# A change to a kernel

A Trainium2 kernel in raw Bass for eight cores. Each change is traced through the code before it is run; then its result is given, and at the end why.

## The inputs

The reference program's inputs, by name, type and shape, before any split over the cores:

~~~text
L0_attn_x: float32 [8, 512, 128]
L0_attn_w_qkv: float32 [384, 128]
L0_attn_w_proj: float32 [128, 128]
L0_attn_b_proj: float32 [128]
L0_ffn_Wr: float32 [128, 8]
L0_ffn_br: float32 [8]
L0_ffn_W1: float32 [8, 128, 128]
L0_ffn_b1: float32 [8, 128]
L0_ffn_W2: float32 [8, 128, 128]
L0_ffn_b2: float32 [8, 128]
L1_attn_Wq: float32 [128, 128]
L1_attn_bq: float32 [128]
L1_attn_Wk: float32 [128, 128]
L1_attn_bk: float32 [128]
L1_attn_Wv: float32 [128, 128]
L1_attn_bv: float32 [128]
L1_attn_Wo: float32 [128, 128]
L1_attn_bo: float32 [128]
L1_ffn_w_gate: float32 [352, 128]
L1_ffn_w_up: float32 [352, 128]
L1_ffn_w_down: float32 [128, 352]
~~~

## The kernel

This version passes the check below. Parts that the changes do not touch are left out, as marked.

~~~python
from contextlib import ExitStack
import concourse.bass as bass
from concourse import mybir
CORES = 8
P = 128
T, D = 512, 128
NT = T // P
H, DH = 16, 8
HG = 4
G = H // HG
E = 8
CAP = CORES * T // E
I = 352
IP = 384
IC = IP // P
BLOCK = 16
U = H * NT
LAG = 26
PVLAG = 2
LAST_LAG, LAST_PVLAG = 16, 8
HALF = T // 2
PAIR = 2
S_RING, RING = 2, 3
P_RING = 4
ROWS = 64
# ... lines 26 to 35 left out
EPS = 1e-5
# ... lines 37 to 41 left out
X = mybir.AxisListType.X
OWN, LAST = 0, CORES
UNITS = range(CORES + 1)
START = [n * U for n in range(CORES)] + [(CORES + 3) * U]
ATTENTION = [(at + 16 * g, (kind, g)) for g in range(G) for at, kind in ((15, "negsplit"), (19, "neg"))]
ATTENTION += [(at + 16 * (WITH * f + WITH - 1), (kind, f)) for f in range(G // WITH) for at, kind in (
# ... lines 48 to 54 stand in the diff
] + [(-33 + 7 * g, ("rows", g)) for g in range(G)]
PREPARE_BESIDE = [
    (-66, ("load",)), (-60, ("stats", 0)), (-58, ("ln", 0)), (-44, ("xT", 0)), (-36, ("q",)), (-32, ("qsplit",)),
    (-32, ("k",)), (-27, ("ksplit",)), (-14, ("xb",)), (-4, ("v",)),
# ... lines 59 to 66 left out
EXPERTS = [(130, ("gate",)), (132, ("xg",)), (138, ("maskT",)), (138, ("xgT",))]
EXPERTS += [(U * (2 + e // 4) + (12, 24, 44, 52)[e % 4], ("h", e)) for e in range(E)]
YSTEP = {(t, a): U * 4 + (12, 24, 44, 52)[2 * t + a] if t < 2 else (LAST - 1) * U + 101
         for t in range(NT) for a in range(2)}
EXPERTS += [(at, ("y", *n)) for n, at in YSTEP.items()]
# ... lines 72 to 89 stand in the diff
WARM = {
    OWN: [(-57, ("warm", 12, "consts")), (-23, ("warm", 16, "v"))],
    LAST - 1: [(99, ("warm", 5, "turned")), (112, ("warm", 4, "rstd2")), (114, ("warm", 3, "xn2")),
# ... lines 93 to 100 stand in the diff
def pieces_of(unit):
    if unit == OWN + 1:
        return sorted([(-START[unit] - 32, ("load",))] + ATTENTION + PREPARE_BESIDE[1:] + ROUTE_BESIDE,
                      key=lambda s: s[0])
    return ((ATTENTION_LAST if unit == LAST else ATTENTION)
            + (PREPARE_LAST + GATED if unit == LAST else PREPARE if unit == OWN else PREPARE_BESIDE)
            + ([] if unit == LAST else ROUTE_OWN if unit == OWN else ROUTE if unit == LAST - 1 else ROUTE_BESIDE)
            + (EXPERTS + LATER if unit == OWN else []) + (WEIGHTS if unit == LAST - 1 else []) + WARM.get(unit, []))
SCHEDULE = sorted(((START[unit] + at, piece, unit) for unit in UNITS for at, piece in pieces_of(unit)),
                  key=lambda s: s[0])
STEPS = range(SCHEDULE[0][0], SCHEDULE[-1][0] + 1)
# ... lines 112 to 118 stand in the diff
    for unit in UNITS:
        if 0 <= step - lag - START[unit] < U:
            return unit, step - lag - START[unit]
    return None
def turned_at(step):
    for unit in UNITS:
# ... lines 125 to 134 left out
    for unit in UNITS:
# ... lines 136 to 145 left out
def banks():
    of, turn, wide = {}, 0, 0
    for step in STEPS:
# ... lines 149 to 153 left out
        for piece, unit in AT_STEP[step]:
            if piece[0] in FILLING:
                if tile_at(step, 0):
                    of[piece, unit] = turn % RING
                    turn += 1
                elif turned_at(step):
                    of[piece, unit] = RING + wide % (BANKS - RING)
                    wide += 1
                else:
                    of[piece, unit] = wide % BANKS
# ... lines 164 to 170 stand in the diff
    if _piece[0] == "ln" and _last:
        XN_READER[_piece, _unit] = _last
    if _piece[0] == "xT":
# ... lines 174 to 189 left out
        if piece[0] not in ("proj", "logits") or tile_at(at, 0) is None:
# ... lines 191 to 201 left out
def ordinals():
    n, of = {}, {}
# ... lines 204 to 206 left out
    for step in STEPS:
# ... lines 208 to 213 left out
        for unit, block, cols in columns_at(step):
            if cols.stop == T:
                event("block", unit, block)
        for piece, unit in AT_STEP[step]:
# ... lines 218 to 226 left out
def upto(kind, *at):
    return ORDINAL[(kind,) + at] + 1
def times(piece, unit):
    return ORDINAL[("piece", piece), unit] + 1
def fills(piece, unit):
    return ORDINAL[("fill", BANK[piece, unit]), piece, unit] + 1
def two_layers(nc, x, wq0, wk0, wv0, wp0, bp0, wr, br, w1, b1, w2, b2,
               wq1, bq1, wk1, bk1, wv1, bv1, wo1, bo1, wg, wu, wd, earlier, out):
    with ExitStack() as ctx:
        def sb(name, shape, dt=F32):
            return ctx.enter_context(nc.sbuf_tensor(name, shape, dt))
        def sem(name):
            return ctx.enter_context(nc.semaphore(name))
        ident = sb("ident", [P, P])
        identb = sb("identb", [P, P], BF16)
        upto_here = sb("upto_here", [P, P], BF16)
        before = sb("before", [P, P], BF16)
        onesb = sb("onesb", [P, P], BF16)
        iota8 = sb("iota8", [P, NT, E], I32)
        power = sb("power", [P, NT])
# ... lines 247 to 252 left out
        wo = [sb(f"wo{l}", [P, P]) for l in range(2)]
        bo = [sb(f"bo{l}", [P, P]) for l in range(2)]
# ... lines 255 to 268 left out
        wamax, wscale, wrec = (sb(f"w{n}", [P, 3, IP // BLOCK]) for n in ("amax", "scale", "rec"))
# ... lines 270 to 282 left out
        oT = sb("oT", [P, T])
# ... lines 284 to 290 left out
        xb = [sb(f"xb{s}", [P, NT, D]) for s in range(2)]
        stats = sb("stats", [P, NT, 6])
        moments = sb("moments", [P, 4, NT, 2])
        var_eps = sb("var_eps", [P, 4, NT])
        rstd = sb("rstd", [P, 4, NT])
        xc = xq = sb("xc", [P, NT, D])
        xg = sb("xg", [P, NT, D])
        xgT = sb("xgT", [P, T])
        xn = sb("xn", [P, NT, D])
        xT = sb("xT", [P, T])
# ... lines 301 to 324 left out
        xamax, xscale, xrec = (sb(f"x{n}", [P, NT * D // BLOCK]) for n in ("amax", "scale", "rec"))
        free = prob[:].rearrange("p b h t -> p (b h t)")
        silu2, hm, y_out, hq = (free[:, at:at + n * w].rearrange("p (n w) -> p n w", n=n)
                                for at, n, w in ((0, NT, I), (NT * I, NT, I), (2 * NT * I, NT, D),
# ... lines 329 to 334 stand in the diff
        raw, wval, wmagic = (sb(name, [P, 3, IP])[:] for name in ("raw", "wval", "wmagic"))
        wgrid = wval
        def bank(name, *n):
            return ctx.enter_context(nc.psum_tensor(name, [P, *n, T], F32))
        ps_s = [bank(f"ps_s{n}", PAIR) for n in range(S_RING)]
        ps_pv = bank("ps_pv")
        ps_side = [bank(f"ps_ring{n}")[:] for n in range(RING)]
# ... lines 342 to 350 left out
        weights_in = [sem(f"weights_in{n}") for n in range(2)]
# ... lines 352 to 364 left out
        oT_ready = sem("oT_ready")
        stats_ready = sem("stats_ready")
# ... lines 367 to 374 left out
        copied = [sem(f"copied{n}") for n in range(BANKS)]
        var_ready = sem("var_ready")
        rstd_ready = [sem(f"rstd_ready{n}") for n in range(4)]
        xn_ready = [sem(f"xn_ready{n}") for n in range(4)]
# ... lines 379 to 381 left out
        xb_ready = sem("xb_ready")
        shifted_ready = sem("shifted_ready")
        expl_ready = sem("expl_ready")
        mask_ready = sem("mask_ready")
# ... lines 386 to 391 stand in the diff
        xq_ready = sem("xq_ready")
        tanh_ready = sem("tanh_ready")
# ... lines 394 to 400 left out
        hq_padded = sem("hq_padded")
        stored = sem("stored")
        SCALE = (float(DH) ** -0.5, float(D) ** -0.5)
# ... lines 404 to 406 left out
        loads = [[(dst[:], src) for dst, src in of] for of in (
# ... lines 408 to 428 left out
        def bcast(m, n):
            return m.unsqueeze(len(m.shape)).to_broadcast(list(m.shape) + [n])
        def blocks(m, d):
            return m.rearrange("p t (b k) -> p t b k", k=BLOCK)
        def wait_copied(engine, piece, unit):
            engine.wait_ge(copied[BANK[piece, unit]], fills(piece, unit))
        def wait_filled(engine, piece, unit):
            engine.wait_ge(filled[BANK[piece, unit]], fills(piece, unit))
# ... lines 437 to 456 left out
        def split_in_three(engine, op, part, src, rest, done, first=True):
# ... lines 458 to 467 left out
        def round_to_grid(engine, op, val, magic):
            op.tensor_tensor(val, val, magic, ALU.add)
            engine.drain()
            op.tensor_tensor(val, val, magic, ALU.subtract)
            engine.drain()
        def elementwise(engine, op, step, piece, unit):
# ... lines 474 to 477 left out
            if kind == "ln":
# ... lines 479 to 484 left out
                else:
# ... lines 486 to 488 left out
                    last = op.tensor_tensor(xn[:], xc[:], bcast(rstd[:, n, :], D), ALU.mult)
                last.then_inc(xn_ready[n], 1)
            if kind in ("qsplit", "ksplit"):
                j = "qk".index(kind[0])
                if unit == OWN:
                    engine.wait_ge(parts_ready[j], 1)
                    bank = BANK[(kind[0],), unit]
# ... lines 496 to 505 left out
            if kind == "xb":
                if unit == 0:
                    engine.wait_ge(bo_in, 16)
                if unit == LAST:
                    engine.wait_ge(weights_in[1], 16 * len(loads[1]))
                if unit >= 2:
                    wait_copied(engine, ("proj",), unit - 2)
                layer = layer_of(unit)
                op.tensor_tensor(xb[unit % 2][:], norm_of(layer, unit)[:],
                                 bo[layer][:].unsqueeze(1).to_broadcast([P, NT, D]), ALU.add)\
                  .then_inc(xb_ready, 1)
# ... lines 517 to 532 stand in the diff
                engine.wait_ge(hrec_ready, piece[1] + 1)
                op.tensor_tensor(blocks(hid[:, ts, :], I), blocks(hid[:, ts, :], I), bcast(hrec[:, ts, :], BLOCK),
                                 ALU.mult).then_inc(hv_ready, 1)
            if kind == "fmh":
                ts = slice(2 * piece[1], 2 * piece[1] + 2)
                engine.wait_ge(hm_ready, piece[1] + 1)
                round_to_grid(engine, op, hid[:, ts, :], hm[:, ts, :])
                for t in range(ts.start, ts.stop):
                    op.tensor_tensor(blocks(hq[:, t:t + 1, 0:I], I), blocks(hid[:, t:t + 1, :], I),
                                     bcast(hscale[:, t:t + 1, :], BLOCK), ALU.mult).then_inc(hq_ready[piece[1]], 1)
        block = ctx.enter_context(nc.Block())
        @block.sync
        def _(sp):
# ... lines 546 to 602 left out
            for a in range(2):
                wait_copied(sp, ("down", a), LAST)
                ts = slice(2 * a, 2 * a + 2)
# ... lines 606 to 608 left out
        def _(pool):
            gp = nc.gpsimd
# ... lines 611 to 617 left out
            def other_constants():
# ... lines 619 to 644 left out
                pool.drain()
                gp.memset(wval[:, 0, 0:1], 0.0).then_inc(raw_zeroed, 1)
            for step in STEPS:
                for piece, unit in AT_STEP[step]:
                    kind = piece[0]
                    if kind == "ln":
                        n = piece[1]
                        if (piece, unit) in XN_READER:
                            wait_copied(pool, *XN_READER[piece, unit])
                        pool.wait_ge(var_ready, upto("var", unit, n))
                        gp.tensor_scalar(var_eps[:, n, :], moments[:, n, :, 1], EPS, 0.0, ALU.add, ALU.add)
# ... lines 656 to 663 stand in the diff
                        pool.wait_ge(max_done, upto("pair", unit, last // PAIR - 1))
                        if upto("neg", unit, piece[1]) > 1:
                            wait_filled(pool, ("neg", piece[1] - 1 if piece[1] else G - 1), unit if piece[1] else unit - 1)
                        hs = slice(first // 8 % 2, first // 8 % 2 + of // 8)
                        neg = negmax[:, unit % 2, first:last].rearrange("p (h t a) -> p a h t", a=2, t=NT)
                        split_in_three(pool, gp, lambda n: negparts_by_part[:, n, :, hs], neg, negrest[:, :, hs],
                                       negparts_ready)
                    if kind == "place":
                        pool.wait_ge(weights_in[1], 16 * len(loads[1]))
                        for j in range(2):
# ... lines 674 to 679 stand in the diff
                          .then_inc(w_valued, 1)
                    if kind == "wround":
                        pool.wait_ge(w_magic, 1)
                        gp.tensor_tensor(wval, wval, wmagic, ALU.add)
                        pool.drain()
                        gp.tensor_tensor(wval, wval, wmagic, ALU.subtract)
                        pool.drain()
                        gp.tensor_tensor(blocks(wgrid, IP), blocks(wval, IP), bcast(wscale[:], BLOCK), ALU.mult)\
                          .then_inc(w_ready, 1)
                    if (piece, unit) == (("xb",), OWN):
                        pool.wait_ge(xn_ready[0], 1)
# ... lines 691 to 695 left out
        def _(act):
            sc = nc.scalar
# ... lines 698 to 702 left out
            for step in STEPS:
                at = turned_at(step)
                if at and at[1] % PAIR == 0:
                    for unit, u in ((at[0], at[1] + n) for n in range(PAIR)):
                        b, hh = turned_tile(unit, u)
                        bank = BANK[("turned", u), unit]
                        wait_filled(act, ("turned", u), unit)
                        if hh == 0 and upto("block", unit, b) > P_RING:
                            act.wait_ge(block_done, upto("block", unit, b) - P_RING)
                        sc.activation(prob[:, b % P_RING, hh, :], ps_side[bank], ACT.Exp).then_inc(copied[bank], 1)
                for piece, unit in AT_STEP[step]:
                    kind, side = piece[0], BANK.get((piece, unit), 0)
                    ps, ps_copied = ps_side[side], copied[side]
                    if kind == "rows" and unit == LAST:
                        send_rows(act, piece[1], unit, 1)
                    if kind == "neg":
                        wait_filled(act, piece, unit)
                        wait_sent(act, unit, piece[1])
# ... lines 721 to 727 stand in the diff
                    if kind in ("q", "k"):
                        layer, j = layer_of(unit), "qk".index(kind)
                        wait_filled(act, piece, unit)
                        scale = SCALE[layer] if j == 0 else 1.0
# ... lines 732 to 755 left out
                    if kind == "h":
                        e = piece[1]
                        if e == 0:
                            act.wait_ge(weights_in[0], 16 * len(loads[0]))
                        wait_filled(act, piece, unit)
                        sc.activation(hT[:, e, :], ps[:], ACT.Relu, bias=b1_sb[:, e:e + 1]).then_inc(ps_copied, 1)
                    if kind == "maskT":
                        act.wait_ge(raw_zeroed, 1)
                        wait_filled(act, piece, unit)
                        sc.activation(chosenT[0:E, :], ps[0:E, :], ACT.Copy)
                        sc.activation(otherT[0:E, :], ps[0:E, :], ACT.Copy, bias=1.0, scale=-1.0)\
# ... lines 767 to 773 stand in the diff
                    if kind == "wT":
                        n = piece[1]
                        wait_filled(act, piece, unit)
                        dst = wgu_T[:, n, 0:I] if n < 2 else wd_T[:].rearrange("p c k -> p (c k)")
                        sc.activation(dst, ps[:, 0:dst.shape[1]], ACT.Copy).then_inc(ps_copied, 1)
        @block.tensor
        def _(pe):
            te = nc.tensor
            pe.wait_ge(consts_ready, N_FIRST)
            def wait_side_free(step, piece, unit):
                wait_bank_free(pe, piece, unit)
                if BANK[piece, unit] >= RING and unit > OWN:
                    done = upto("pair", unit if unit == LAST and step > START[LAST] else LAST - 1, U // PAIR - 1)
                    pe.wait_ge(max_done, done)
# ... lines 788 to 795 stand in the diff
                for _ in range(n):
                    te.matmul(ps_pv[:], identb[:], zeros[:], start=True, stop=True)
            def event(name, unit):
                return {
# ... lines 800 to 813 stand in the diff
            for step in STEPS:
                at = tile_at(step, 0)
                if at and at[1] % PAIR == 0:
# ... lines 817 to 832 left out
                    warm = 2 if unit == OWN and u < LAG else 1 if unit == LAST and u < LAST_LAG else 0
                else:
                    scores, warm = [], 0
                at = turned_at(step)
                turned = at is not None and at[1] % PAIR == 0
# ... lines 838 to 844 left out
                for a in range(2):
                    if turned:
                        bank, rows = BANK[("turned", u + a), unit], slice(ROWS * a, ROWS * (a + 1))
# ... lines 848 to 856 left out
                for unit, b, cols in columns_at(step):
                    g, kt = b // NT, b % NT
                    if cols.start == 0:
                        if b == 0:
                            wait_copied(pe, ("v",), unit)
                        if kt == 0 and g % WITH == 0 and upto("o", unit, g // WITH) > 1:
                            pe.wait_ge(pv_read, upto("o", unit, g // WITH) - 1)
                        wait_copied(pe, ("turned", last_of(unit, b)), unit)
                    for hh in range(HG):
                        last = te.matmul(ps_pv[SQUARE * hh:SQUARE * (hh + 1), cols],
# ... lines 867 to 869 left out
                    if cols.stop == T:
                        last.then_inc(block_done, 1)
# ... lines 872 to 878 stand in the diff
                            wait_copied(pe, ("turned", U - 1), unit if step > START[unit] else unit - 1)
                        pe.wait_ge(*event(piece[2], unit))
                        keep_warm(piece[1])
                    if kind == "neg":
# ... lines 883 to 889 stand in the diff
                        for t in range(NT):
                            last = te.matmul(ps[:, P * t:P * (t + 1)], oT[:, P * t:P * (t + 1)], wo[layer][:],
                                             start=True, stop=True)
                        last.then_inc(ps_filled, 1)
                    if kind == "xT":
                        pe.wait_ge(xn_ready[piece[1]], times(piece, unit))
# ... lines 896 to 938 left out
                    if kind == "h":
                        e = piece[1]
                        te.matmul(ps[:], w1_sb[:, e, :], xgT[:], start=True, stop=False)
                        te.matmul(ps[:], elsewhere[:, e, :], otherT[:], start=False, stop=True)\
                          .then_inc(ps_filled, 1)
                    if kind == "y":
                        t, a = piece[1:]
                        tokens = slice(P * t, P * (t + 1))
                        if a == 0:
                            te.matmul(ps[:, 0:D], chosenT[:, tokens], b2_sb[:], start=True, stop=False)
                        for e in range(4 * a, 4 * a + 4):
                            last = te.matmul(ps[:, 0:D], hT[:, e, tokens], w2_sb[:, e, :], start=(a == 1 and e == 4),
# ... lines 951 to 958 stand in the diff
                                  start=True, stop=True).then_inc(ps_filled, 1)
                    if kind == "hqT":
                        t = piece[1]
                        pe.wait_ge(hq_ready[t // 2], t % 2 + 1)
                        pe.wait_ge(hq_padded, 1)
                        for c in range(IC):
                            last = te.transpose(ps[:, P * c:P * (c + 1)], hq[:, t, P * c:P * (c + 1)], ident[:])
                        last.then_inc(ps_filled, 1)
                    if kind == "down":
# ... lines 968 to 972 left out
                        last.then_inc(ps_filled, 1)
                    if kind == "wT":
                        n = piece[1]
                        pe.wait_ge(w_ready, 1)
                        for c in range(IC):
                            rows = P if n == 2 else min(P, I - P * c)
                            last = te.transpose(ps[:, P * c:P * c + rows], wgrid[0:rows, n, P * c:P * (c + 1)],
                                                ident[0:rows, 0:rows])
                        last.then_inc(ps_filled, 1)
        @block.vector
        def _(dve):
# ... lines 984 to 996 stand in the diff
                return lowered(rec)
            def magic_of(magic, val):
                ve.tensor_scalar(magic.bitcast(U32), val.bitcast(U32), 0x7F800000, None, ALU.bitwise_and)
                dve.drain()
                return ve.tensor_scalar(magic, magic, 1.0, 1.5 * 2.0 ** 22, ALU.max, ALU.mult)
# ... lines 1002 to 1005 left out
            for step in STEPS:
# ... lines 1007 to 1012 left out
                for at, piece, unit in vector_reads_at(step):
                    kind, side, slot = piece[0], BANK.get((piece, unit), 0), unit % 2
                    ps, ps_copied = ps_side[side], copied[side]
# ... lines 1016 to 1042 left out
                    if kind == "osum":
                        dve.wait_ge(pv_read, upto("o", unit, piece[1]))
                        ve.reciprocal(rsum[:], pv_turned[:, :, WITH * DH:WITH * (DH + 1)]).then_inc(rsum_ready, 1)
                    if kind == "oscale":
                        f = piece[1]
                        dve.wait_ge(rsum_ready, upto("o", unit, f))
                        values = slice(WITH * DH * f, WITH * DH * (f + 1))
                        ve.tensor_tensor(o_sb[:, :, values].rearrange("p b (n d) -> p b n d", n=WITH),
                                         pv_turned[:, :, 0:WITH * DH].rearrange("p b (n d) -> p b n d", n=WITH),
                                         bcast(rsum[:], DH), ALU.mult).then_inc(o_scaled, 1)
# ... lines 1053 to 1059 stand in the diff
                        ve.tensor_tensor(after[:], ps[:].rearrange("p (t d) -> p t d", t=NT), xb[slot][:], ALU.add)\
                          .then_inc(ps_copied, 1)
                    if kind == "v" and unit == LAST:
                        wait_filled(dve, piece, unit)
                        bias = bv1_sb[:].rearrange("p (h j) -> p h j", j=DH).unsqueeze(1)
                        ve.tensor_tensor(vx[slot][:, :, :, 0:DH], ps[:].rearrange("p (t h j) -> p t h j", t=NT, j=DH),
                                         bias.to_broadcast([P, NT, H, DH]), ALU.add).then_inc(ps_copied, 1)
                    if kind == "logits":
                        if unit == OWN:
                            dve.wait_ge(weights_in[0], 16 * len(loads[0]))
# ... lines 1070 to 1130 left out
                    if kind == "gated":
                        t, a = piece[1:]
                        wait_filled(dve, ("y", t, a), unit)
                        ps, ps_copied = ps_side[BANK[("y", t, a), unit]], copied[BANK[("y", t, a), unit]]
                        if a == 0:
                            ve.tensor_scalar(routed[:, t, :], ps[:, 0:D], gate[:, t:t + 1], None, ALU.mult)\
                              .then_inc(ps_copied, 1)
                        else:
                            dve.drain()
# ... lines 1140 to 1153 stand in the diff
                        ve.scalar_tensor_tensor(out=silu2[:, t, :], in0=silu2[:, t, :], scalar=1.0,
                                                in1=ps[:, 0:I], op0=ALU.add, op1=ALU.mult).then_inc(ps_copied, 1)
                    if kind == "hid":
                        t = piece[1]
# ... lines 1158 to 1164 stand in the diff
                        a = piece[1]
                        ts = slice(2 * a, 2 * a + 2)
                    if kind == "hmax":
                        for t in range(ts.start, ts.stop):
                            wait_copied(dve, ("up", t), unit)
                        maxima(hamax[:, ts, :], blocks(hid[:, ts, :], I)).then_inc(hamax_ready, 1)
                    if kind == "hscale":
                        dve.wait_ge(hamax_ready, a + 1)
                        scale_of(hscale[:, ts, :], hamax[:, ts, :]).then_inc(hscale_ready, 1)
                    if kind == "hrec":
                        dve.wait_ge(hscale_ready, a + 1)
                        ve.reciprocal(hrec[:, ts, :], hscale[:, ts, :]).then_inc(hinverse_ready, 1)
                    if kind == "hlow":
                        dve.wait_ge(hinverse_ready, a + 1)
                        lowered(hrec[:, ts, :]).then_inc(hrec_ready, 1)
                    if kind == "hmagic":
                        dve.wait_ge(hv_ready, a + 1)
# ... lines 1182 to 1187 stand in the diff
                    if kind == "wscale":
                        dve.wait_ge(raw_in, 16 * (len(raw_loads) + 1))
                        maxima(wamax[:], blocks(raw, IP))
                        scales(wamax[:], wscale[:], wrec[:]).then_inc(w_scaled, 1)
                    if kind == "wmagic":
                        dve.wait_ge(w_valued, 1)
                        magic_of(wmagic, wval).then_inc(w_magic, 1)
                    if kind == "place":
                        dve.wait_ge(biases_in, 16 * len(bias_loads))
                        ve.tensor_scalar(bq1s[:], bqk1[:, 0:1], SCALE[1], None, ALU.mult).then_inc(bias_scaled, 1)
# ... lines 1198 to 1226 left out
    for core in range(CORES):
# ... lines 1228 to 1237 left out
~~~

## The check

Each version is built for the chip and then run in the instruction-level simulator with its race detector on. The run must end, and the outputs must be finite and agree with the reference within bounds. A version can fail by a data race, a semaphore race, a deadlock, NaN or inf, wrong values, a read of memory that it has not written, or a refusal by the build. The simulator fills memory that was never written with NaN and refuses most reads of bytes that still belong to an earlier tile.

## Change 1, to the kernel above

~~~diff
--- before.py
+++ after.py
@@ -48,7 +48,7 @@
     (44, "o"), (46, "osum"), (48, "oscale"))] + [(98, ("oback",)), (100, ("proj",))]
 ATTENTION_LAST = [(at + 8 * q, (kind, q)) for q in range(H // PAIR) for at, kind in ((7, "negsplit"), (11, "neg"))]
 ATTENTION_LAST += [(at + 26 * f, (kind, f)) for f in range(G // WITH) for at, kind in (
-    (56, "o"), (58, "osum"), (60, "oscale"))] + [(88, ("oback",)), (90, ("proj",))]
+    (56, "o"), (58, "osum"), (60, "oscale"))] + [(84, ("open",)), (88, ("oback",)), (90, ("proj",)), (90, ("again",)), (91, ("rest",))]
 PREPARE = [
     (-72, ("load",)), (-60, ("stats", 0)), (-58, ("ln", 0)), (-52, ("xT", 0)), (-48, ("q",)), (-45, ("qsplit",)),
     (-43, ("k",)), (-40, ("ksplit",)), (-24, ("v",)), (-57, ("xb",)),
@@ -72,18 +72,20 @@
 EXPERTS += [(at + (13 if n[0] > 1 else 3), ("gated", *n)) for n, at in YSTEP.items()]
 PREPARE_LAST = [
     (-60, ("count",)), (-59, ("x2",)), (-43, ("stats", 1)), (-42, ("ln", 1)), (-38, ("xT", 1)), (-36, ("k",)),
-    (-35, ("q",)), (-34, ("qsplit",)), (-34, ("ksplit",)), (-31, ("v",)), (-30, ("xb",)),
+    (-35, ("q",)), (-34, ("qsplit",)), (-34, ("ksplit",)), (-31, ("v",)), (-30, ("xb",)), (-32, ("xbc",)),
 ] + [(-33, ("rows", g)) for g in range(G)] + [(-46, ("zeros",))]
 GATED = [
-    (97, ("stats", 3)), (98, ("ln", 3)), (99, ("xmax",)), (100, ("fqx",)), (101, ("fmx",)), (110, ("xqT",)),
-    (112, ("silu", 0)), (112, ("up", 0)), (113, ("silu", 1)), (113, ("up", 1)), (114, ("hid", 0)), (115, ("hid", 1)),
+    (92, ("square",)), (93, ("factors",)),
+    (92, ("xmax", 0)), (93, ("fqx", 0)), (94, ("fmx", 0)), (95, ("xmax", 1)), (96, ("fqx", 1)), (97, ("fmx", 1)),
+    (110, ("xqT", 0)), (111, ("silu", 0)), (111, ("up", 0)), (112, ("silu", 1)), (112, ("up", 1)), (113, ("xqT", 1)),
+    (114, ("hid", 0)), (115, ("hid", 1)),
     (116, ("hmax", 0)), (117, ("silu", 2)), (117, ("up", 2)), (118, ("hscale", 0)), (119, ("silu", 3)),
     (119, ("up", 3)), (120, ("hrec", 0)), (121, ("hid", 2)), (122, ("hlow", 0)), (123, ("fqh", 0)), (124, ("hid", 3)),
     (125, ("hmax", 1)), (126, ("hmagic", 0)), (127, ("fmh", 0)), (128, ("hscale", 1)), (129, ("hrec", 1)),
     (130, ("hlow", 1)), (131, ("fqh", 1)), (132, ("hmagic", 1)), (133, ("fmh", 1)), (134, ("hqT", 0)),
     (135, ("hqT", 1)), (137, ("hqT", 2)), (138, ("hqT", 3)), (139, ("down", 0)), (140, ("down", 1)),
 ]
-WEIGHTS = [(65, ("wscale",)), (67, ("wval",)), (78, ("wmagic",)), (80, ("wround",)), (103, ("wT", 0)), (118, ("wT", 1)),
+WEIGHTS = [(82, ("centre",)), (65, ("wscale",)), (67, ("wval",)), (78, ("wmagic",)), (80, ("wround",)), (103, ("wT", 0)), (118, ("wT", 1)),
            (122, ("wT", 2))]
 LATER = [(22, ("loads", 0)), (38, ("loads", 1)), (U + 6, ("biases", 0)), (2 * U + 6, ("biases", 1)),
          (3 * U + 6, ("biases", 2)), (4 * U + 6, ("biases", 3)), (5 * U + 6, ("raw",)), (5 * U + 40, ("place",))]
@@ -93,8 +95,7 @@
                (118, ("warm", 5, "logits"))],
     LAST: [(-59, ("warm", 7, "count")), (-43, ("warm", 5, "stats1")), (-39, ("warm", 4, "rstd1")),
            (-32, ("warm", 8, "first_q")), (-29, ("warm", 6, "first_v")),
-           (89, ("warm", 5, "turned")), (97, ("warm", 5, "summed")), (98, ("warm", 5, "var3")),
-           (98, ("warm", 5, "rstd3")), (101, ("warm", 5, "xrec")), (102, ("warm", 7, "xm")), (111, ("warm", 3, "xq")),
+           (94, ("warm", 5, "xrec0")), (95, ("warm", 7, "xm0")),
            (120, ("warm", 5, "hamax0")), (123, ("warm", 5, "hrec0")), (125, ("warm", 5, "hamax1")),
            (130, ("warm", 5, "hrec1")), (131, ("warm", 5, "hv1")), (133, ("warm", 5, "hm1"))],
 }
@@ -112,7 +113,7 @@
 AT_STEP = {step: [] for step in STEPS}
 for _at, _piece, _unit in SCHEDULE:
     AT_STEP[_at].append((_piece, _unit))
-FILLING = ("neg", "proj", "xT", "q", "k", "v", "logits", "count", "maskT", "xgT", "h", "y", "xqT",
+FILLING = ("neg", "proj", "again", "rest", "xT", "q", "k", "v", "logits", "count", "maskT", "xgT", "h", "y", "xqT",
            "silu", "up", "hqT", "down", "wT")
 BANKS = RING + S_RING * PAIR
 def tile_at(step, lag):
@@ -164,7 +165,7 @@
                     wide += 1
     return of
 BANK = banks()
-SOURCE = {("h", 0): ("xgT",), ("y", 0, 0): ("h", E - 1), ("silu", 0): ("xqT",), ("down", 0): ("hqT", 1),
+SOURCE = {("h", 0): ("xgT",), ("y", 0, 0): ("h", E - 1), ("silu", 0): ("xqT", 0), ("silu", 2): ("xqT", 1), ("down", 0): ("hqT", 1),
           ("down", 1): ("hqT", NT - 1), ("logits",): ("xT", 2)}
 XN_READER, _last = {}, None
 for _, _piece, _unit in SCHEDULE:
@@ -329,6 +330,14 @@
                                                  (2 * NT * I + T, NT, IP)))
         hid, hqT = (hidden[:, at:at + n * w].rearrange("p (n w) -> p n w", n=n)
                     for at, n, w in ((0, NT, I), (NT * I, NT, IP)))
+        wo_c = sb("wo_c", [P, P])
+        bo_c = sb("bo_c", [P, P])
+        means_in = sb("means_in", [P, 2, 6])
+        means = sb("means", [P, 2, 2])
+        xbc = sb("xbc", [P, NT, D])
+        sumsq = sb("sumsq", [P, NT])
+        half_rstd = sb("half_rstd", [P, NT])
+        half_square = sb("half_square", [P, NT])
         hamax, hscale, hrec = (sb(f"h{n}", [P, NT, I // BLOCK]) for n in ("amax", "scale", "rec"))
         xv = hidden[:, 0:T].rearrange("p (t d) -> p t d", t=NT)
         xm = hm.rearrange("p n w -> p (n w)")[:, 0:T].rearrange("p (t d) -> p t d", t=NT)
@@ -386,6 +395,10 @@
         tally_ready = sem("tally_ready")
         gate_ready = sem("gate_ready")
         xg_ready = sem("xg_ready")
+        centred = sem("centred")
+        xbc_ready = sem("xbc_ready")
+        half_rstd_ready = sem("half_rstd_ready")
+        factors_ready = sem("factors_ready")
         xrec_ready = sem("xrec_ready")
         xv_ready = sem("xv_ready")
         xm_ready = sem("xm_ready")
@@ -517,16 +530,21 @@
             if kind == "xg":
                 engine.wait_ge(gate_ready, 1)
                 op.tensor_tensor(xg[:], xn[:], bcast(gate[:], D), ALU.mult).then_inc(xg_ready, 1)
+            if kind in ("fqx", "fmx"):
+                a = piece[1]
+                ts, of = slice(2 * a, 2 * a + 2), slice(16 * a, 16 * (a + 1))
             if kind == "fqx":
-                engine.wait_ge(xrec_ready, 1)
-                op.tensor_tensor(blocks(xv[:], D), blocks(xn[:], D),
-                                 bcast(xrec[:].rearrange("p (t b) -> p t b", t=NT), BLOCK), ALU.mult)\
-                  .then_inc(xv_ready, 1)
+                bank = BANK[("proj",), unit]
+                engine.wait_ge(xrec_ready, a + 1)
+                op.tensor_tensor(blocks(xv[:, ts, :], D),
+                                 blocks(ps_side[bank].rearrange("p (t d) -> p t d", t=NT)[:, ts, :], D),
+                                 bcast(xrec[:, of].rearrange("p (t b) -> p t b", t=2), BLOCK), ALU.mult)\
+                  .then_inc(copied[bank] if a else xv_ready, 1)
             if kind == "fmx":
-                engine.wait_ge(xm_ready, 1)
-                round_to_grid(engine, op, xv[:], xm[:])
-                op.tensor_tensor(blocks(xq[:], D), blocks(xv[:], D),
-                                 bcast(xscale[:].rearrange("p (t b) -> p t b", t=NT), BLOCK), ALU.mult)\
+                engine.wait_ge(xm_ready, a + 1)
+                round_to_grid(engine, op, xv[:, ts, :], xm[:, ts, :])
+                op.tensor_tensor(blocks(xq[:, ts, :], D), blocks(xv[:, ts, :], D),
+                                 bcast(xscale[:, of].rearrange("p (t b) -> p t b", t=2), BLOCK), ALU.mult)\
                   .then_inc(xq_ready, 1)
             if kind == "fqh":
                 ts = slice(2 * piece[1], 2 * piece[1] + 2)
@@ -656,8 +674,6 @@
                         pool.drain()
                         gp.tensor_tensor(rstd[:, n, :], var_eps[:, n, :], power[:], ALU.pow)\
                           .then_inc(rstd_ready[n], 1)
-                        if n == 3:
-                            gp.memset(hq[:, :, I:IP], 0.0).then_inc(hq_padded, 1)
                     if kind == "negsplit":
                         of = 8 if unit == LAST else 16
                         first, last = of * piece[1], of * (piece[1] + 1)
@@ -674,6 +690,25 @@
                             for g in range(G):
                                 last = gp.tensor_copy(wqk[1][j][:, 32 * g:32 * (g + 1)], by_group(wqk_in[1][j], g))
                         last.then_inc(placed[1], 1)
+                    if kind == "xbc":
+                        pool.wait_ge(centred, 3)
+                        pool.wait_ge(var_ready, upto("var", LAST, 1))
+                        gp.tensor_tensor(xbc[:], x2[:], bcast(moments[:, 1, :, 0], D), ALU.subtract)
+                        pool.drain()
+                        gp.tensor_tensor(xbc[:], xbc[:], bo_c[:].unsqueeze(1).to_broadcast([P, NT, D]), ALU.add)\
+                          .then_inc(xbc_ready, 1)
+                    if kind == "factors":
+                        wait_copied(pool, ("again",), unit)
+                        gp.tensor_scalar(var_eps[:, 3, :], sumsq[:], 1.0 / D, EPS, ALU.mult, ALU.add)
+                        pool.drain()
+                        gp.tensor_tensor(rstd[:, 3, :], var_eps[:, 3, :], power[:], ALU.pow)
+                        pool.drain()
+                        gp.tensor_scalar(half_rstd[:], rstd[:, 3, :], 0.5, 0.0, ALU.mult, ALU.add)\
+                          .then_inc(half_rstd_ready, 1)
+                        pool.drain()
+                        gp.tensor_tensor(half_square[:], half_rstd[:], rstd[:, 3, :], ALU.mult)\
+                          .then_inc(factors_ready, 1)
+                        gp.memset(hq[:, :, I:IP], 0.0).then_inc(hq_padded, 1)
                     if kind == "wval":
                         pool.wait_ge(w_scaled, 1)
                         gp.tensor_tensor(blocks(wval, IP), blocks(raw, IP), bcast(wrec[:], BLOCK), ALU.mult)\
@@ -721,7 +756,22 @@
                         sent = slice(32 * (piece[1] % 2), 32 * (piece[1] % 2 + 1)) if unit == LAST else slice(0, 64)
                         sc.activation(negT[sent, :], ps[sent, 0:P // 2].bitcast(BF16), ACT.Copy)\
                           .then_inc(ps_copied, 1)
-                    if kind in ("xT", "xgT", "xqT"):
+                    if kind == "xqT":
+                        tokens = slice(HALF * piece[1], HALF * (piece[1] + 1))
+                        wait_filled(act, piece, unit)
+                        sc.activation(xT[:, tokens], ps[:, tokens], ACT.Copy).then_inc(ps_copied, 1)
+                    if kind == "square":
+                        bank = BANK[("again",), unit]
+                        wait_filled(act, ("again",), unit)
+                        for t in range(NT):
+                            last = sc.activation(xg[:, t, :], ps_side[bank][:, P * t:P * (t + 1)], ACT.Square,
+                                                 accum_out=sumsq[:, t:t + 1])
+                        last.then_inc(copied[bank], 1)
+                        wait_filled(act, ("rest",), unit)
+                        bank = BANK[("rest",), unit]
+                        sc.activation(x3[:].rearrange("p t d -> p (t d)"), ps_side[bank][:], ACT.Copy)\
+                          .then_inc(copied[bank], 1)
+                    if kind in ("xT", "xgT"):
                         dst = xgT if kind == "xgT" else xT_routed if piece == ("xT", 2) else xT
                         wait_filled(act, piece, unit)
                         sc.activation(dst[:], ps[:], ACT.Copy).then_inc(ps_copied, 1)
@@ -767,7 +817,10 @@
                           .then_inc(ps_copied, 1)
                     if kind == "silu":
                         wait_filled(act, piece, unit)
-                        sc.activation(silu2[:, piece[1], :], ps[:, 0:I], ACT.Tanh, scale=0.5).then_inc(tanh_ready, 1)
+                        if piece[1] == 0:
+                            act.wait_ge(half_rstd_ready, 1)
+                        sc.activation(silu2[:, piece[1], :], ps[:, 0:I], ACT.Tanh,
+                                      scale=half_rstd[:, piece[1]:piece[1] + 1]).then_inc(tanh_ready, 1)
                     if kind == "hqT":
                         wait_filled(act, piece, unit)
                         sc.activation(hqT[:, piece[1], :], ps[:, 0:IP], ACT.Copy).then_inc(ps_copied, 1)
@@ -788,8 +841,8 @@
                 source = ("xT", layer_of(unit)) if piece[0] in ("q", "k", "v") else SOURCE.get(piece)
                 if source and BANK[source, unit] != BANK[piece, unit]:
                     wait_copied(pe, source, unit)
-            def turn(ps, ps_filled, src):
-                for t in range(NT):
+            def turn(ps, ps_filled, src, tiles=range(NT)):
+                for t in tiles:
                     last = te.transpose(ps[:, P * t:P * (t + 1)], src(t), ident[:])
                 last.then_inc(ps_filled, 1)
             def keep_warm(n):
@@ -800,14 +853,13 @@
                     "consts": (consts_ready, N_FIRST),
                     "turned": (pv_read, upto("o", unit, G // WITH - 1)),
                     "v": (qkv_weights_in, 16 * len(qkv_loads)), "xn2": (xn_ready[2], LAST),
-                    "rstd1": (rstd_ready[1], 1), "rstd2": (rstd_ready[2], LAST), "rstd3": (rstd_ready[3], 1),
+                    "rstd1": (rstd_ready[1], 1), "rstd2": (rstd_ready[2], LAST),
                     "first_q": (parts_ready[0], 3 * LAST + 1),
                     "first_v": (copied[BANK[("v",), LAST]], fills(("v",), LAST)),
-                    "stats1": (stats_ready, upto("var", LAST, 1)), "var3": (var_ready, upto("var", LAST, 3)),
+                    "stats1": (stats_ready, upto("var", LAST, 1)),
                     "logits": (copied[BANK[("logits",), LAST - 1]], fills(("logits",), LAST - 1)),
                     "count": (copied[BANK[("count",), LAST]], fills(("count",), LAST)),
-                    "summed": (copied[BANK[("proj",), LAST]], fills(("proj",), LAST)),
-                    "xrec": (xrec_ready, 1), "xm": (xm_ready, 1), "xq": (xq_ready, 1),
+                    "xrec0": (xrec_ready, 1), "xm0": (xm_ready, 1),
                     "hamax0": (hamax_ready, 1), "hamax1": (hamax_ready, 2),
                     "hrec0": (hrec_ready, 1), "hrec1": (hrec_ready, 2), "hv1": (hv_ready, 2), "hm1": (hm_ready, 2),
                 }[name]
@@ -872,7 +924,7 @@
                 for piece, unit in AT_STEP[step]:
                     kind, side, layer = piece[0], BANK.get((piece, unit), 0), layer_of(unit)
                     ps, ps_filled = ps_side[side], filled[side]
-                    if kind in FILLING:
+                    if kind in FILLING and (piece, unit) not in ((("proj",), LAST), (("again",), LAST)):
                         wait_side_free(step, piece, unit)
                     if kind == "warm":
                         if unit > OWN:
@@ -883,7 +935,26 @@
                         pe.wait_ge(negparts_ready, 3 * upto("neg", unit, piece[1]))
                         te.transpose(ps[:, 0:P // 2].bitcast(BF16),
                                      negparts[:], identb[:]).then_inc(ps_filled, 1)
-                    if kind == "proj":
+                    if kind == "open":
+                        pe.wait_ge(xbc_ready, 1)
+                        for of in (("proj",), ("again",)):
+                            wait_side_free(step, of, unit)
+                            te.matmul(ps_side[BANK[of, unit]][:], ident[:], xbc[:].rearrange("p t d -> p (t d)"),
+                                      start=True, stop=False)
+                    if kind in ("proj", "again") and unit == LAST:
+                        pe.wait_ge(oT_ready, unit + 1)
+                        for t in range(NT):
+                            last = te.matmul(ps[:, P * t:P * (t + 1)], oT[:, P * t:P * (t + 1)], wo_c[:],
+                                             start=False, stop=(t == NT - 1))
+                        last.then_inc(ps_filled, 1)
+                    elif kind == "rest":
+                        pe.wait_ge(xb_ready, unit + 1)
+                        te.matmul(ps[:], ident[:], xb[unit % 2][:].rearrange("p t d -> p (t d)"), start=True, stop=False)
+                        for t in range(NT):
+                            last = te.matmul(ps[:, P * t:P * (t + 1)], oT[:, P * t:P * (t + 1)], wo[1][:],
+                                             start=False, stop=(t == NT - 1))
+                        last.then_inc(ps_filled, 1)
+                    elif kind == "proj":
                         if unit == 0:
                             pe.wait_ge(weights_in[0], 16 * len(loads[0]))
                         pe.wait_ge(oT_ready, unit + 1)
@@ -951,8 +1022,8 @@
                                              stop=(e == 4 * a + 3))
                         last.then_inc(ps_filled, 1)
                     if kind == "xqT":
-                        pe.wait_ge(xq_ready, 1)
-                        turn(ps, ps_filled, lambda t: xq[:, t, :])
+                        pe.wait_ge(xq_ready, piece[1] + 1)
+                        turn(ps, ps_filled, lambda t: xq[:, t, :], range(2 * piece[1], 2 * piece[1] + 2))
                     if kind in ("silu", "up"):
                         t = piece[1]
                         te.matmul(ps[:, 0:I], xT[:, P * t:P * (t + 1)], wgu_T[:, int(kind == "up"), 0:I],
@@ -984,13 +1055,13 @@
             ve = nc.vector
             def maxima(amax, src):
                 return ve.tensor_reduce(amax, src, X, ALU.max, apply_absolute_value=True)
-            def scale_of(scale, amax):
-                return ve.tensor_scalar(scale, amax, 1.0 / 6.0, 1e-12, ALU.mult, ALU.max)
+            def scale_of(scale, amax, least=1e-12):
+                return ve.tensor_scalar(scale, amax, 1.0 / 6.0, least, ALU.mult, ALU.max)
             def lowered(rec):
                 return ve.tensor_scalar(rec, rec, 1.0 - 2.0 ** -24, None, ALU.mult)
-            def scales(amax, scale, rec):
+            def scales(amax, scale, rec, least=1e-12):
                 dve.drain()
-                scale_of(scale, amax)
+                scale_of(scale, amax, least)
                 dve.drain()
                 ve.reciprocal(rec, scale)
                 dve.drain()
@@ -1053,7 +1124,7 @@
                     if kind == "oback":
                         dve.wait_ge(o_scaled, upto("o", unit, G // WITH - 1))
                         ve.transpose(oT[:], o_sb[:].rearrange("p b j -> p (b j)")).then_inc(oT_ready, 1)
-                    if kind == "proj":
+                    if kind == "proj" and unit != LAST:
                         wait_filled(dve, piece, unit)
                         dve.wait_ge(xb_ready, unit + 1)
                         after = x1_own if unit == OWN else x1
@@ -1140,14 +1211,33 @@
                             ve.scalar_tensor_tensor(out=routed[:, t, :], in0=ps[:, 0:D], scalar=gate[:, t:t + 1],
                                                     in1=routed[:, t, :], op0=ALU.mult, op1=ALU.add)\
                               .then_inc(ps_copied, 1)
+                    if kind == "centre":
+                        dve.wait_ge(weights_in[1], 16 * len(loads[1]))
+                        for n, of in enumerate((wo[1], bo[1])):
+                            last = ve.bn_stats(means_in[:, n, :], of[:])
+                        last.then_inc(centred, 1)
+                        dve.wait_ge(centred, 1)
+                        for n in range(2):
+                            last = ve.bn_aggr(means[:, n, :], means_in[:, n, :])
+                        last.then_inc(centred, 1)
+                        dve.wait_ge(centred, 2)
+                        for n, (to, of) in enumerate(((wo_c, wo[1]), (bo_c, bo[1]))):
+                            last = ve.tensor_scalar(to[:], of[:], means[:, n, 0:1], None, ALU.subtract)
+                        last.then_inc(centred, 1)
+                    if kind in ("xmax", "fqx", "fmx"):
+                        ts, of = slice(2 * piece[1], 2 * piece[1] + 2), slice(16 * piece[1], 16 * (piece[1] + 1))
                     if kind == "xmax":
-                        dve.wait_ge(xn_ready[3], 1)
-                        maxima(xamax[:], xn[:].rearrange("p t (b k) -> p (t b) k", k=BLOCK))
+                        wait_filled(dve, ("proj",), unit)
+                        maxima(xamax[:, of], ps_side[BANK[("proj",), unit]]
+                               .rearrange("p (b k) -> p b k", k=BLOCK)[:, of, :])
                     if kind == "fqx":
-                        scales(xamax[:], xscale[:], xrec[:]).then_inc(xrec_ready, 1)
+                        scales(xamax[:, of], xscale[:, of], xrec[:, of], 1e-12 * EPS ** 0.5).then_inc(xrec_ready, 1)
                     if kind == "fmx":
-                        dve.wait_ge(xv_ready, 1)
-                        magic_of(xm[:], xv[:]).then_inc(xm_ready, 1)
+                        if piece[1]:
+                            wait_copied(dve, ("proj",), unit)
+                        else:
+                            dve.wait_ge(xv_ready, 1)
+                        magic_of(xm[:, ts, :], xv[:, ts, :]).then_inc(xm_ready, 1)
                     if kind == "silu":
                         t = piece[1]
                         dve.wait_ge(tanh_ready, t + 1)
@@ -1158,7 +1248,9 @@
                         wait_copied(dve, ("silu", t), unit)
                         wait_filled(dve, ("up", t), unit)
                         up_bank = BANK[("up", t), unit]
-                        ve.scalar_tensor_tensor(out=hid[:, t, :], in0=silu2[:, t, :], scalar=0.5,
+                        if t == 0:
+                            dve.wait_ge(factors_ready, 1)
+                        ve.scalar_tensor_tensor(out=hid[:, t, :], in0=silu2[:, t, :], scalar=half_square[:, t:t + 1],
                                                 in1=ps_side[up_bank][:, 0:I], op0=ALU.mult, op1=ALU.mult)\
                           .then_inc(copied[up_bank], 1)
                     if kind in ("hmax", "hscale", "hrec", "hlow", "hmagic"):
@@ -1182,6 +1274,8 @@
                         magic_of(hm[:, ts, :], hid[:, ts, :]).then_inc(hm_ready, 1)
                     if kind == "down":
                         wait_filled(dve, piece, unit)
+                        if piece[1] == 0:
+                            wait_copied(dve, ("rest",), unit)
                         ts = slice(2 * piece[1], 2 * piece[1] + 2)
                         ve.tensor_tensor(y_out[:, ts, :], ps[:, 0:2 * D].rearrange("p (t d) -> p t d", t=2),
                                          x3[:, ts, :], ALU.add).then_inc(ps_copied, 1)
~~~

### Trace

**Step 1. The diff in order.**
- ATTENTION_LAST gains `open` 84, `again` 90, `rest` 91.
- PREPARE_LAST gains `xbc` -32.
- GATED drops `stats 3`/`ln 3`, adds `square` 92 and `factors` 93, and splits `xmax`, `fqx`, `fmx`, `xqT` into halves.
- WEIGHTS gains `centre` 82. The warm list shrinks. FILLING gains `again`, `rest`. SOURCE is keyed on the `xqT` halves.
- Eight SBUF tensors and four semaphores are added.
- `elementwise`: `fqx` reads the proj bank; the second half increments `copied`.
- Pool: `hq` memset moved, `xbc` and `factors` added.
- ACT: `square`, half `xqT`, tanh scale from `half_rstd`.
- PE: `turn` takes tiles, early opening, three projections.
- DVE: no final proj add; `centre`, halved maxima and scales, a pointer scalar in `hid`, a `rest` wait in `down`.

**Step 2. Can another fill take the opened banks before step 90?** START[LAST] is 11*64 = 704, and the last unit's tiles occupy relative steps 0 to 63. With LAST_LAG 16, turned tiles run 16 to 79. `neg` ends at 11+56 = 67. Unit 7's `wT` pieces sit at 551, 566 and 570 absolute. No piece in FILLING stands between 84 and 90. At 90 neither tiles nor turned tiles are active, so `wide % BANKS` gives proj bank w, again w+1, rest w+2 (mod 7). Opening early therefore meets the same fill ordinal as at 90. `wait_side_free(step, of, unit)` runs in `open` for both banks, including the `max_done` wait for the score banks.

**Step 3. Accumulation.** `open` writes all 512 fp32 columns, one 2 KiB bank, with start=True. Four matmuls follow at columns 0, 128, 256, 384 with start=False, the last with stop=True. The PSUM page of the Trainium skill says start clears a whole bank's bits over the written quadrants, and that later matmuls add where the bit is set. The two open groups are in different banks, and `keep_warm` starts only in `ps_pv`. `rest` has its own bank. The sums are intact. PE then raises `filled` once per bank on the last matmul.

**Step 4. Does the removed "turned" warm expose `ps_pv`?** The next warm is at 94. PE has already passed `pe.wait_ge(oT_ready, unit + 1)` at 90. `oback` waits on `o_scaled`, and so follows `o` reading `ps_pv`. The removed wait is replaced by a stronger one.

**Step 5. Centring.** `centre` waits for `loads[1]`. It raises `centred` to 1 after two `bn_stats`, to 2 after two `bn_aggr`, and to 3 after two subtractions, and waits between stages. Pool's `xbc` needs 3 and the layer-1 variance, so `x2` and `moments[:, 1, :, 0]` exist. Each row of wo runs over output columns, so removing row means centres the product, and bo likewise. The shapes [P,6] and [P,2] fit. Which tensor `norm_of(1, LAST)` returns is left out; the centred sum agrees with `rest` if it is `x2`.

**Step 6. Moments and factors.** ACT squares four 128-column slices of the again bank, with sums to `sumsq[:, t]`, and increments `copied` once on the last. Scratch `xg` was last read by PE for `xgT`, whose fill ACT itself waited for. Pool waits for that copy, forms rstd with a drain at each dependence, then r/2 and r²/2. silu(rg)·ru = 0.5r²·g·u·(1+tanh(rg/2)). ACT uses r/2 as scale, DVE forms (tanh+1)·g and then multiplies by `half_square` and the up bank. The factors are right. Quantisation commutes with a positive row scale, and the floor is scaled by EPS**0.5. `hid` has one PSUM tensor and an SBUF pointer scalar, which is legal.

**Step 7. Who runs `fqx`?** It now reads PSUM, which GpSimd cannot do; the PSUM page of the Trainium skill says such an instruction is refused. `elementwise(engine, op, ...)` takes either engine. The pool line `(piece, unit) == (("xb",), OWN)` waits on `xn_ready[0]`, so for OWN another engine writes `xn`. The dispatch for the gated pieces of LAST is left out. `bank = BANK[(kind[0],), unit]` in `qsplit` suggests that a non-Pool caller already reads PSUM through this helper. This stays open, with DVE the likelier caller.

**Step 8. Is `xv` safe from `hid 0`?** `xv` half 1 is columns 256 to 511 of `hidden`; `hid 0` writes 0 to 351. `silu 0` now depends only on xqT 0, so PE no longer orders half 1 before `hid 0`. `hid 0` waits on silu 0, up 0 and `factors_ready`, none of which would follow `fmx 1` if Pool ran it. On Pool that would be a race over columns 256 to 351. On DVE, `fmx 1` at 97 precedes silu 0 at 111, whose `copied` increment `hid 0` at 114 waits for, which closes this read-before-write. The answer turns on the same hidden dispatch, and the Pool case would be refused earlier by step 7.

**Step 9. Counters for the halves.** `xrec_ready` 1, 2; `xm_ready` 1, 2; `xq_ready` 1, 2. `xv_ready` gets 1 from the first half; the second raises `copied` of the proj bank, for which DVE waits before its magic. Thus one copied increment per fill: proj by `fqx 1`, again and rest by ACT.

**Step 10. Bank reuse and cycles.** xqT0 w+3, silu0 w+4, up0 w+5, silu1 w+6, up1 w, xqT1 w+1, silu2 w+2, up2 w+3, silu3 w+4, up3 w+5. up1 waits for `fqx 1`, xqT1 for the squares, silu2 for the rest copy, silu3 for DVE's silu 0, up3 for hid 0. PE passes 90 and 91 before ACT needs both banks at 92. Pool needs only ACT at 93. The warm at 94 needs DVE's `fqx 0`, and that needs only proj filled. No cycle forms. `silu 2` waits for xqT 1 through SOURCE.

**Step 11. Aliases.** The `hq` padding and `xm` lie over `prob`. Pool's memset follows again copied, and DVE's `xm` follows proj filled; PE issues both fills after the last PV matmuls, whose inputs needed every Exp. `x3` is written by ACT after `rest` is filled, and `down 0` waits for it with `wait_copied(dve, ("rest",), unit)`. What `hidden` and `x3` alias is left out.

**Step 12. Space.** Growth is 512+512+48+16+2048+48 bytes, about 3.2 KB per partition; the total cannot be formed. The total semaphore count is also hidden.

**Step 13. Weighing.** No printed line fails on every schedule. The riskiest new access is the PSUM read in `fqx`, with the `xv`/`hid` overlap beside it; both close if DVE runs the last unit's elementwise pieces, its wait for silu 0 ordering the second. The early-opened banks close at `wait_side_free(step, of, unit)`. The forecast is a pass, with a build refusal as the main alternative.

Verdict before the run: it passes the check (chance of passing: 72 in 100).

### Result

The version passed the check. It also gave the right result on a Trainium2 chip.

## Why change 1 passed

A near version failed with a data race:

~~~text
PsumBankConflict: PSUM bank conflict (core 0): Activation READ(ps_ring1) and the earlier DVE READ(ps_ring1) both use PSUM bank 6, partitions 0-31, and nothing orders them: the earlier instruction is DVE instruction #613 and engine Activation is only synchronized with DVE instructions through #612.
Prior Instruction I-8306 : DVE TensorReduce wait:S[filled1]>=229 out=[dt.float32@xamax_set:[[32, 128], [1, 16]]] in=[dt.float32@ps_ring1_set:[[512, 128], [16, 16], [1, 16]]] op=AluOpType.max axis=AxisListType.X apply_absolute_value=True 
[cut]
~~~

From that version to this one (the hunks that bear on the fault; 4 others are left out):

~~~diff
--- before.py
+++ after.py
@@ -49,5 +49,5 @@
 ATTENTION_LAST = [(at + 8 * q, (kind, q)) for q in range(H // PAIR) for at, kind in ((7, "negsplit"), (11, "neg"))]
 ATTENTION_LAST += [(at + 26 * f, (kind, f)) for f in range(G // WITH) for at, kind in (
-    (56, "o"), (58, "osum"), (60, "oscale"))] + [(84, ("open",)), (88, ("oback",)), (90, ("proj",)), (91, ("rest",))]
+    (56, "o"), (58, "osum"), (60, "oscale"))] + [(84, ("open",)), (88, ("oback",)), (90, ("proj",)), (90, ("again",)), (91, ("rest",))]
 PREPARE = [
     (-72, ("load",)), (-60, ("stats", 0)), (-58, ("ln", 0)), (-52, ("xT", 0)), (-48, ("q",)), (-45, ("qsplit",)),
@@ -114,5 +114,5 @@
 for _at, _piece, _unit in SCHEDULE:
     AT_STEP[_at].append((_piece, _unit))
-FILLING = ("neg", "proj", "rest", "xT", "q", "k", "v", "logits", "count", "maskT", "xgT", "h", "y", "xqT",
+FILLING = ("neg", "proj", "again", "rest", "xT", "q", "k", "v", "logits", "count", "maskT", "xgT", "h", "y", "xqT",
            "silu", "up", "hqT", "down", "wT")
 BANKS = RING + S_RING * PAIR
@@ -765,10 +762,10 @@
                         sc.activation(xT[:, tokens], ps[:, tokens], ACT.Copy).then_inc(ps_copied, 1)
                     if kind == "square":
-                        bank = BANK[("proj",), unit]
-                        wait_filled(act, ("proj",), unit)
+                        bank = BANK[("again",), unit]
+                        wait_filled(act, ("again",), unit)
                         for t in range(NT):
                             last = sc.activation(xg[:, t, :], ps_side[bank][:, P * t:P * (t + 1)], ACT.Square,
                                                  accum_out=sumsq[:, t:t + 1])
-                        last.then_inc(squared, 1)
+                        last.then_inc(copied[bank], 1)
                         wait_filled(act, ("rest",), unit)
                         bank = BANK[("rest",), unit]
@@ -940,15 +937,21 @@
                                      negparts[:], identb[:]).then_inc(ps_filled, 1)
                     if kind == "open":
-                        for of, ready, src in ((("proj",), (xbc_ready, 1), xbc),
-                                               (("rest",), (xb_ready, unit + 1), xb[unit % 2])):
+                        pe.wait_ge(xbc_ready, 1)
+                        for of in (("proj",), ("again",)):
                             wait_side_free(step, of, unit)
-                            pe.wait_ge(*ready)
-                            te.matmul(ps_side[BANK[of, unit]][:], ident[:], src[:].rearrange("p t d -> p (t d)"),
+                            te.matmul(ps_side[BANK[of, unit]][:], ident[:], xbc[:].rearrange("p t d -> p (t d)"),
                                       start=True, stop=False)
-                    if kind in ("proj", "rest") and unit == LAST:
+                    if kind in ("proj", "again") and unit == LAST:
                         pe.wait_ge(oT_ready, unit + 1)
                         for t in range(NT):
-                            last = te.matmul(ps[:, P * t:P * (t + 1)], oT[:, P * t:P * (t + 1)],
-                                             (wo_c if kind == "proj" else wo[1])[:], start=False, stop=(t == NT - 1))
+                            last = te.matmul(ps[:, P * t:P * (t + 1)], oT[:, P * t:P * (t + 1)], wo_c[:],
+                                             start=False, stop=(t == NT - 1))
+                        last.then_inc(ps_filled, 1)
+                    elif kind == "rest":
+                        pe.wait_ge(xb_ready, unit + 1)
+                        te.matmul(ps[:], ident[:], xb[unit % 2][:].rearrange("p t d -> p (t d)"), start=True, stop=False)
+                        for t in range(NT):
+                            last = te.matmul(ps[:, P * t:P * (t + 1)], oT[:, P * t:P * (t + 1)], wo[1][:],
+                                             start=False, stop=(t == NT - 1))
                         last.then_inc(ps_filled, 1)
                     elif kind == "proj":
~~~

The most fragile place is step 92, where ACT's `square` and DVE's `("xmax", 0)` both become ready once the projection is done, with no wait between them. In the near version both used `BANK[("proj",), unit]`. ACT squared out of it after `wait_filled(act, ("proj",), unit)`, and DVE reduced it after its own wait. The printed hunks do not show what waited for `squared`; the reduction in the message carries only the wait for `filled1`, and the detector found nothing that orders the two reads. The message names a DVE TensorReduce into `xamax` and an unordered Activation read of `ps_ring1`, bank 6. The cut text does not show the Activation instruction; `square` is the likely one.

The rule comes from the PSUM page: two different engines on one bank and quadrant collide, reads against reads included. The message applies the same rule.

This version computes the centred sum twice. `("again",)` is in `FILLING`, and `of[piece, unit] = wide % BANKS` with BANKS = 7 gives it the bank after proj's. `bank = BANK[("again",), unit]` moves ACT there, while DVE keeps the proj bank. Each bank then has one reader engine, ordered after PE by `filled`. Its next fill is ordered by `copied`: ACT's last Square for again, the second `fqx` for proj. `rest` sits in a third bank, read only by ACT.

The trace in hindsight. Step 2 decided it, with proj, again and rest at w, w+1 and w+2; step 9 added one `copied` increment per fill. The trace never asked whether ACT's Square and DVE's reduce could meet in one bank, although its bank numbers answer that. Step 13 named the `fqx` PSUM read as riskiest instead.

Steps 7 and 8 rested on the left-out dispatch of `elementwise`. The clean build and run show that Pool does not execute the `fqx` PSUM read; DVE stays the likely caller. The pass also settles, for this build, the hidden space and semaphore totals of step 12, and shows no fault from the `hidden`/`x3` aliases of step 11 or from `norm_of` in step 5.

To carry over. When a change lets ACT and DVE both read a matmul result straight from PSUM, check that the two reads use different banks or are ordered by a semaphore, since two reads of one bank and quadrant also collide.
